# A change to a kernel

A Trainium2 kernel in raw Bass. Each change is traced through the code before it is run; then its result is given, and at the end why.

## The inputs

From the reference program:

~~~python
kernel_name = 'mk_conv_seq_d2_conv_nhwc384_r2_1a9451'
~~~

The reference program's inputs, by name, type and shape:

~~~text
x: float32 [8, 32, 32, 192]
L0_conv_w1: float32 [32, 17, 8, 24, 24, 2]
L0_conv_b1: float32 [32, 17, 8, 24, 2]
L0_conv_norm1_w: float32 [192]
L0_conv_norm1_b: float32 [192]
L0_conv_norm2_w: float32 [192]
L0_conv_norm2_b: float32 [192]
L0_conv_mlp_w1: float32 [192, 768]
L0_conv_mlp_b1: float32 [768]
L0_conv_mlp_w2: float32 [768, 192]
L0_conv_mlp_b2: float32 [192]
L1_conv_norm1_scale: float32 [192]
L1_conv_norm1_bias: float32 [192]
L1_conv_Wu: float32 [192, 192]
L1_conv_bu: float32 [192]
L1_conv_Wg: float32 [192, 192]
L1_conv_bg: float32 [192]
L1_conv_A: float32 [192, 192]
L1_conv_norm2_scale: float32 [192]
L1_conv_norm2_bias: float32 [192]
L1_conv_mlp_w1: float32 [192, 768]
L1_conv_mlp_b1: float32 [768]
L1_conv_mlp_w2: float32 [768, 192]
L1_conv_mlp_b2: float32 [192]
~~~

## The kernel

This version passes the check below. Parts that the changes do not touch are left out, as marked.

~~~python
import itertools
from contextlib import ExitStack
import numpy as np
import concourse.bass as bass
from concourse import mybir
F32 = mybir.dt.float32
F32R = mybir.dt.float32r
ALU = mybir.AluOpType
ACT = mybir.ActivationFunctionType
P = 128
B, H, W, C = 8, 32, 32, 192
WF = W // 2 + 1
NB, BS = 8, 24
HID = 4 * C
TOK = B * H * W
NT = TOK // P
TPB = NT // B
HH = P // W
HALF = C // 2
NH = NB // 2
NG = WF // 2
GT = 4
NGRP = NT // GT
GTOK = GT * P
MT = HID // P
C1 = C - P
STEPS = 8
EPS0, EPS1 = 1e-5, 1e-6
def dft_tables():
    h = np.arange(H)
    th = 2 * np.pi * np.outer(h, h) / H
    co, si = np.cos(th) / np.sqrt(H), np.sin(th) / np.sqrt(H)
    fw, iw = np.zeros((W, W)), np.zeros((W, W))
    for k in range(W // 2):
        fw[:, 2 * k] = co[:, k]
        iw[2 * k, :] = co[k] * (1 if k == 0 else 2)
        if k:
            fw[:, 2 * k + 1] = -si[:, k]
            iw[2 * k + 1, :] = -2 * si[k]
    fw[:, 1], iw[1, :] = co[:, W // 2], co[W // 2]
    eye = np.eye(HH)
    fwd_w, inv_w = np.kron(eye, fw), np.kron(eye, iw)
    fc = np.block([[co, -si], [si, co]])
    ic = np.block([[co, si], [-si, co]])
    z = np.zeros((2 * H, 2 * H))
    fwd_h = np.block([[fc, z], [z, fc]])
    inv_h = np.block([[ic, z], [z, ic]])
    fwd_h0 = np.zeros((P, 3 * 2 * H))
    fwd_h0[0:H, 0:2 * H] = fc[0:H]
    fwd_h0[2 * H:, 2 * H:4 * H] = fc
    fwd_h0[H:2 * H, 4 * H:] = fc[0:H]
    return [a.astype(np.float32) for a in (fwd_w, inv_w, fwd_h, fwd_h0, inv_h)]
def block_ones():
    s = np.zeros((NH, 2, NH, B, 2 * H))
    for n in range(NH):
        s[n, 0, n] = 1
    return s.reshape(NH, -1).astype(np.float32)
def passed(eng, sem, value):
    if not isinstance(value, int) or value > 0:
        eng.wait_ge(sem, value)
def words(tile_):
    return itertools.cycle([tile_[:, k:k + 1] for k in range(tile_.shape[1])])
def held(nc, dve, scratch, sem, value):
    passed(dve, sem, value)
    nc.vector.memset(next(scratch), 0.0)
def rolled(eng, count, body, head=1, tail=2):
    for i in range(head):
        body(i)
    with eng.Fori(head, count - tail) as i:
        body(i)
    for i in range(count - tail, count):
        body(i)
def build(nc, t, out):
    ctx = ExitStack()
    with ctx:
        X = ctx.enter_context(nc.sbuf_tensor("X", [P, NT, C], F32))
        mv = ctx.enter_context(nc.sbuf_tensor("mv", [P, NT, 2], F32))
        ident = ctx.enter_context(nc.sbuf_tensor("ident", [P, P], F32))
        F1 = nc.dram_tensor("rows_spectrum", [W, H, B, C], F32, kind="Internal").ap()
        F2 = nc.dram_tensor("rows_mixed", [B, H, W, C], F32, kind="Internal").ap()
        fourier(nc, t, X, F1, F2)
        with nc.sbuf_tensor("XS", [P, NT, C], F32) as XS:
            inverse_rows(nc, t, X, XS, mv, ident, F2)
            mlp(nc, t, "L0_conv_", "norm2_w", "norm2_b", ACT.Gelu, EPS0, XS, X, mv, ident, None)
        gated_scan(nc, t, X, mv, ident)
        mlp(nc, t, "L1_conv_", "norm2_scale", "norm2_bias", ACT.Gelu_apprx_tanh, EPS1, X, X, mv, ident, out)
def fourier(nc, t, X, F1, F2):
    with ExitStack() as ctx:
        def sb(name, shape, dt=F32):
            return ctx.enter_context(nc.sbuf_tensor(name, shape, dt))
        def sem(name):
            return ctx.enter_context(nc.semaphore(name))
        fwd_w = sb("fwd_w", [P, P])
        fwd_h = sb("fwd_h", [P, P])
        fwd_h0 = sb("fwd_h0", [P, 6 * H])
        inv_h = sb("inv_h", [P, P])
        gamma = sb("gamma", [HALF, 2])
        beta = sb("beta", [HALF, 2])
        dc = sb("dc", [HALF, 2])
        st = sb("st", [P, TPB, 6])
        mvb = sb("mvb", [P, TPB, 2])
        scratch = words(sb("scratch", [P, 16]))
        sd = sb("sd", [P, TPB])
        rs = sb("rs", [P, TPB])
        xn = [sb(f"xn{s}", [P, TPB, C]) for s in range(2)]
        d1 = [sb(f"d1{s}", [P, TPB, C]) for s in range(2)]
        d2 = sb("d2", [P, B, C])
        xh = [sb(f"xh{s}", [HALF, 2, B, 2 * H]) for s in range(2)]
        x16 = [sb(f"x16{s}", [HALF, 2, B, H]) for s in range(2)]
        S = [sb(f"S{s}", [HALF + NH, 2 * NH * B, 2 * H]) for s in range(2)]
        Wt = [sb(f"Wt{s}", [HALF + NH, 2, H, 2 * BS]) for s in range(2)]
        cross = [sb(f"cross{s}", [P, 8, BS]) for s in range(2)]
        Y = sb("Y", [P, H, BS])
        Yt = sb("Yt", [P, BS, H])
        Z = sb("Z", [P, B, 2, HALF])
        d3 = sb("d3", [P, B * C])
        ps = ctx.enter_context(nc.psum_tensor("psF", [P, 8, 512], F32))
        consts, zeroed, ones_in = sem("consts"), sem("zeroed"), sem("ones_in")
        x_in = [sem(f"x_in{s}") for s in range(2)]
        stats, aggr, eps_in, rooted, recip, normed = (sem(n) for n in ("stats", "aggr", "eps_in", "rooted", "recip", "normed"))
        rows_done, d1_done, dc_done = sem("rows_done"), sem("d1_done"), sem("dc_done")
        f1_out = [sem(f"f1_out{s}") for s in range(2)]
        d2_in, hdft, xh_done, k16_dft, k16_done = sem("d2_in"), sem("hdft"), sem("xh_done"), sem("k16_dft"), sem("k16_done")
        s_in = [sem(f"s_in{s}") for s in range(2)]
        w_in = [sem(f"w_in{s}") for s in range(2)]
        mixed, crossed, summed, turned, relu = sem("mixed"), sem("crossed"), sem("summed"), sem("turned"), sem("relu")
        inv_done, d3_done, f2_out = sem("inv_done"), sem("d3_done"), sem("f2_out")
        x_v = t["x"].rearrange("b (t hh) w c -> b (hh w) t c", hh=HH)
        f1_w = F1.rearrange("k (t hh) b c -> hh b k t c", hh=HH)
        f1_r = F1.rearrange("(g q) h b c -> g (q h) (b c)", q=4)
        f2_w = F2.rearrange("b h k c -> k h b c")
        w_v = t["L0_conv_w1"].rearrange("h k (s n) i o r -> s k (n i) h (o r)", s=2)
        b_v = t["L0_conv_b1"].rearrange("h k (s n) o r -> s k n h (o r)", s=2)
        N_CONST = 4 + 4
        UNITS = 2 * (NG + 1)
        block = ctx.enter_context(nc.Block())
        def load_weights(eng, g, s, bins=2):
            for k in range(bins):
                eng.dma_start(Wt[s][0:HALF, k], w_v[s, 2 * g + k]).then_inc(w_in[s], 16)
                eng.dma_start(Wt[s][HALF:HALF + NH, k], b_v[s, 2 * g + k]).then_inc(w_in[s], 16)
        def expand(eng, s, src, bins=2):
            for n in range(NH):
                rows = slice(n * BS, (n + 1) * BS)
                dst = S[s][rows].rearrange("p (r n b) f -> p r n b f", r=2, n=NH)[:, :, n, :, 0:bins * H]
                if bins == 2:
                    eng.dma_start(dst, src[rows]).then_inc(s_in[s], 16)
                else:
                    for r in range(2):
                        eng.dma_start(dst[:, r], src[rows, r]).then_inc(s_in[s], 16)
        @block.sync
        def _(sp):
            sp.dma_start(fwd_w[:, :], t["fwd_w"]).then_inc(consts, 16)
            sp.dma_start(fwd_h[:, :], t["fwd_h"]).then_inc(consts, 16)
            sp.dma_start(fwd_h0[:, :], t["fwd_h0"]).then_inc(consts, 16)
            sp.dma_start(inv_h[:, :], t["inv_h"]).then_inc(consts, 16)
            for s in range(2):
                sp.dma_start(gamma[:, s:s + 1], t["L0_conv_norm1_w"].rearrange("(s c o) -> s c o", s=2, o=1)[s]).then_inc(consts, 16)
                sp.dma_start(beta[:, s:s + 1], t["L0_conv_norm1_b"].rearrange("(s c o) -> s c o", s=2, o=1)[s]).then_inc(consts, 16)
            def image(i, s):
                b = 2 * i + s
                passed(sp, x_in[s], 16 * i)
                sp.dma_start(X[:, bass.ds(b * TPB, TPB), :], x_v[b]).then_inc(x_in[s], 16)
            def store_rows(i, s):
                b = 2 * i + s
                sp.wait_ge(d1_done, (b + 1) * 4)
                for hh in range(HH):
                    sp.dma_start(f1_w[hh, b], d1[s][hh * W:(hh + 1) * W]).then_inc(f1_out[s], 16)
            for s in range(2):
                image(0, s)
            with sp.Fori(1, B // 2) as i:
                for s in range(2):
                    image(i, s)
                    store_rows(i - 1, s)
            for s in range(2):
                store_rows(B // 2 - 1, s)
            for s in range(2):
                sp.wait_ge(f1_out[s], 16 * HH * B // 2)
            def spectrum_rows(g):
                sp.dma_start(d2[:, :, :], f1_r[g]).then_inc(d2_in, 16)
            def store_mixed(g):
                sp.wait_ge(d3_done, 4 * (g + 1))
                for q in range(4):
                    if not (isinstance(g, int) and g == 0 and q == 1):
                        sp.dma_start(f2_w[4 * g + q], d3[q * H:(q + 1) * H, :].rearrange("p (b c) -> p b c", b=B)).then_inc(f2_out, 16)
            spectrum_rows(0)
            sp.wait_ge(zeroed, 3)
            for s in range(2):
                sp.dma_start(S[s][HALF:HALF + NH].rearrange("p a f -> p (a f)"), t["block_ones"]).then_inc(ones_in, 16)
            for s in range(2):
                sp.wait_ge(xh_done, 4 * (s + 1))
                expand(sp, s, xh[s])
            sp.wait_ge(k16_dft, 2)
            spectrum_rows(1)
            def group(g, last=False):
                for s in range(2):
                    sp.wait_ge(mixed, 4 * (2 * g + s + 1))
                    if last:
                        load_weights(sp, g + 1, s, 1)
                        expand(sp, s, x16[s], 1)
                    else:
                        load_weights(sp, g + 1, s)
                        sp.wait_ge(xh_done, 4 * (2 * (g + 1) + s + 1))
                        expand(sp, s, xh[s])
                    if s == 0 and not (isinstance(g, int) and g == 0):
                        store_mixed(g - 1)
                if not last and not (isinstance(g, int) and g == NG - 2):
                    sp.wait_ge(hdft, 2 * 2 * (g + 2))
                    spectrum_rows(g + 2)
            group(0)
            group(1)
            with sp.Fori(2, NG - 2) as g:
                group(g)
            group(NG - 2)
            group(NG - 1, True)
            store_mixed(NG - 1)
            sp.wait_ge(d3_done, 4 * (NG + 1))
            sp.dma_start(f2_w[1], d3[0:H, :].rearrange("p (b c) -> p b c", b=B)).then_inc(f2_out, 16)
            sp.wait_ge(f2_out, 16 * 4 * NG)
        @block.gpsimd
        def _(pool):
            nc.gpsimd.memset(S[0][:, :, :], 0.0).then_inc(zeroed, 1)
        @block.scalar
        def _(act):
            for s in range(2):
                load_weights(act, 0, s)
            def root(b):
                act.wait_ge(eps_in, b + 1)
                nc.scalar.activation(sd[:, :], mvb[:, :, 1], ACT.Sqrt).then_inc(rooted, 1)
            def rows_out(i, s):
                b = 2 * i + s
                for q in range(4):
                    act.wait_ge(rows_done, 4 * b + q + 1)
                    if q == 0:
                        passed(act, f1_out[s], 16 * HH * i)
                    nc.scalar.activation(d1[s][:, 2 * q:2 * q + 2, :],
                                         ps[:, 4 * s + q, 0:2 * C].rearrange("p (t c) -> p t c", t=2),
                                         ACT.Copy).then_inc(d1_done, 1)
            def pair(i, last=False):
                root(2 * i + 1)
                rows_out(i, 0)
                if not last:
                    root(2 * i + 2)
                rows_out(i, 1)
            root(0)
            pair(0)
            with act.Fori(1, B // 2 - 1) as i:
                pair(i)
            pair(B // 2 - 1, True)
            def unit(u, bins=2):
                for j in range(4):
                    act.wait_ge(mixed, 4 * u + j + 1)
                    passed(act, summed, 4 * u + j - 1)
                    v = ps[:, j, 0:8 * 2 * BS].rearrange("p (h o r) -> p h o r", h=8, r=2)
                    for k in range(bins):
                        re, im = 2 * k * H, (2 * k + 1) * H
                        nc.scalar.activation(cross[j % 2][re:re + H], v[im:im + H, :, :, 1], ACT.Copy,
                                             scale=-1.0).then_inc(crossed, 1)
                        nc.scalar.activation(cross[j % 2][im:im + H], v[re:re + H, :, :, 1],
                                             ACT.Copy).then_inc(crossed, 1)
            unit(0)
            with act.Fori(1, 2 * NG) as u:
                unit(u)
            for u in range(2 * NG, UNITS):
                unit(u, 1)
        @block.vector
        def _(dve):
            nc.vector.memset(S[1][:, :, :], 0.0).then_inc(zeroed, 1)
            nc.vector.memset(Y[:, :, :], 0.0).then_inc(zeroed, 1)
            dve.wait_ge(consts, 16 * N_CONST)
            nc.vector.tensor_scalar(dc[:, :], beta[:, :], float(np.sqrt(H * W)), None, ALU.mult).then_inc(dc_done, 1)
            def measure(i, s):
                b = 2 * i + s
                dve.wait_ge(x_in[s], 16 * (i + 1))
                held(nc, dve, scratch, aggr, TPB * b)
                for k in range(TPB):
                    nc.vector.bn_stats(st[:, k, :], X[:, b * TPB + k, :]).then_inc(stats, 1)
                passed(dve, normed, TPB * b)
                held(nc, dve, scratch, stats, TPB * (b + 1))
                for k in range(TPB):
                    nc.vector.bn_aggr(mvb[:, k, :], st[:, k, :]).then_inc(aggr, 1)
                dve.wait_ge(aggr, TPB * (b + 1))
                nc.vector.tensor_scalar(mvb[:, :, 1], mvb[:, :, 1], EPS0, None, ALU.add).then_inc(eps_in, 1)
            def normalise(i, s):
                b = 2 * i + s
                dve.wait_ge(rooted, b + 1)
                nc.vector.reciprocal(rs[:, :], sd[:, :]).then_inc(recip, 1)
                dve.wait_ge(recip, b + 1)
                passed(dve, rows_done, 4 * (b - 1))
                for k in range(TPB):
                    nc.vector.tensor_scalar(xn[s][:, k, :], X[:, b * TPB + k, :], mvb[:, k, 0:1], rs[:, k:k + 1],
                                            ALU.subtract, ALU.mult).then_inc(normed, 1)
            def pair(i):
                for s in range(2):
                    measure(i, s)
                    normalise(i, s)
            pair(0)
            with dve.Fori(1, B // 2) as i:
                pair(i)
            def channels_out(u, s, g0=False):
                for q in range(2):
                    dve.wait_ge(hdft, 2 * u + q + 1)
                    if q == 0 and not g0:
                        dve.wait_ge(s_in[s], 16 * NH * (u // 2 if isinstance(u, int) else (u - s) // 2))
                    v = ps[0:HALF, 4 + q, :].rearrange("p (b k r h) -> p r b k h", b=4, k=2, r=2)
                    for r in range(2):
                        nc.vector.tensor_scalar(
                            xh[s][:, r, 4 * q:4 * q + 4, :].rearrange("p b (k h) -> p b k h", k=2),
                            v[:, r], gamma[:, s:s + 1], None, ALU.mult).then_inc(xh_done if not g0 else k16_done, 1)
            for s in range(2):
                channels_out(s, s, True)
                dve.wait_ge(k16_done, 7 * s + 4)
                dve.wait_ge(dc_done, 1)
                nc.vector.tensor_scalar(xh[s][:, 0, :, 0], xh[s][:, 0, :, 0], dc[:, s:s + 1], None,
                                        ALU.add).then_inc(xh_done, 4)
                dve.wait_ge(k16_dft, s + 1)
                v = ps[0:HALF, 6 + s, :].rearrange("p (b r h) -> p r b h", b=B, r=2)
                for r in range(2):
                    nc.vector.tensor_scalar(x16[s][:, r], v[:, r], gamma[:, s:s + 1], None,
                                            ALU.mult).then_inc(k16_done, 1)
                if s == 0:
                    nc.vector.tensor_scalar(dc[:, 0:1], dc[:, 0:1], 1.0, None, ALU.mult).then_inc(k16_done, 1)
            def unit(u, s, g, bins=2):
                for j in range(4):
                    dve.wait_ge(crossed, (16 * u + 4 * (j + 1)) if bins == 2 else
                                16 * 2 * NG + 8 * (u - 2 * NG) + 2 * (j + 1))
                    if j == 0:
                        passed(dve, turned, u)
                    v = ps[:, j, 0:8 * 2 * BS].rearrange("p (h o r) -> p h o r", h=8, r=2)
                    n = 2 * H * bins
                    nc.vector.tensor_tensor(Y[0:n, 8 * j:8 * j + 8, :], v[0:n, :, :, 0], cross[j % 2][0:n],
                                            ALU.add).then_inc(summed, 1)
                dve.wait_ge(summed, 4 * (u + 1))
                passed(dve, relu, u)
                nc.vector.transpose(Yt[:, :, :], Y[:, :, :].rearrange("p h o -> p o h")).then_inc(turned, 1)
                dve.wait_ge(turned, u + 1)
                passed(dve, inv_done, 4 * g)
                nc.vector.tensor_scalar(
                    Z[:, :, s, :].rearrange("p b (n o) -> p b n o", n=NH),
                    Yt[:, :, :].rearrange("p o (n b) -> p b n o", n=NH), 0.0, None, ALU.max).then_inc(relu, 1)
            def inverse_out(g):
                for j in range(4):
                    dve.wait_ge(inv_done, 4 * g + j + 1)
                    if j == 0:
                        passed(dve, f2_out, 16 * (4 * g - 1))
                    nc.vector.tensor_copy(d3[:, 384 * j:384 * j + 384], ps[:, 6 + j % 2, 0:384]).then_inc(d3_done, 1)
            def group(g):
                for s in range(2):
                    if not (isinstance(g, int) and g == NG - 1):
                        channels_out(2 * (g + 1) + s, s)
                    if s == 0 and not (isinstance(g, int) and g == 0):
                        inverse_out(g - 1)
                    unit(2 * g + s, s, g)
            group(0)
            group(1)
            with dve.Fori(2, NG - 1) as g:
                group(g)
            group(NG - 1)
            inverse_out(NG - 1)
            for s in range(2):
                unit(2 * NG + s, s, NG, 1)
            for j in range(4):
                dve.wait_ge(inv_done, 4 * NG + j + 1)
                if j == 0:
                    dve.wait_ge(f2_out, 16 * (4 * NG - 1))
                nc.vector.tensor_copy(d3[0:H, 384 * j:384 * j + 384], ps[0:H, 6 + j % 2, 0:384]).then_inc(d3_done, 1)
        @block.tensor
        def _(pe):
            pe.wait_ge(consts, 16 * N_CONST)
            def rows(i, s):
                b = 2 * i + s
                for q in range(4):
                    pe.wait_ge(normed, TPB * b + 2 * q + 2)
                    if q == 0:
                        passed(pe, d1_done, 4 * (b - 1))
                    pe.matmul(ps[:, 4 * s + q, 0:2 * C], fwd_w[:, :],
                              xn[s][:, 2 * q:2 * q + 2, :].rearrange("p t c -> p (t c)"),
                              start=True, stop=True).then_inc(rows_done, 1)
            for s in range(2):
                rows(0, s)
            with pe.Fori(1, B // 2) as i:
                for s in range(2):
                    rows(i, s)
            def columns(u, s, g):
                if s == 0:
                    pe.wait_ge(d2_in, 16 * (g + 1))
                for q in range(2):
                    if isinstance(g, int) and g == 0:
                        table = fwd_h0[:, 0:4 * H]
                        passed(pe, k16_done, 7 * s)
                    else:
                        table = fwd_h[:, :]
                        pe.wait_ge(xh_done, 4 * (u - 1) + 2 * q + 2)
                    for b in range(4):
                        mm = pe.matmul(ps[0:HALF, 4 + q, P * b:P * b + P],
                                       d2[:, 4 * q + b, HALF * s:HALF * s + HALF], table, start=True, stop=True)
                    mm.then_inc(hdft, 1)
            pe.wait_ge(d1_done, 4 * B)
            for s in range(2):
                columns(s, s, 0)
                for b in range(B):
                    mm = pe.matmul(ps[0:HALF, 6 + s, 2 * H * b:2 * H * b + 2 * H],
                                   d2[:, b, HALF * s:HALF * s + HALF], fwd_h0[:, 4 * H:], start=True, stop=True)
                mm.then_inc(k16_dft, 1)
            def products(u, s, g, bins=2):
                pe.wait_ge(s_in[s], 16 * NH * (g + 1) if bins == 2 else 16 * NH * (NG + 2))
                pe.wait_ge(w_in[s], 64 * (g + 1) if bins == 2 else 64 * NG + 32)
                if isinstance(g, int) and g == 0:
                    pe.wait_ge(ones_in, 32)
                for j in range(4):
                    passed(pe, summed, 4 * (u - 1) + j + 1)
                    for hl in range(8):
                        for k in range(bins):
                            h = 8 * j + hl
                            mm = pe.matmul(ps[2 * H * k:2 * H * k + 2 * H, j, 48 * hl:48 * hl + 48],
                                           S[s][:, :, k * H + h], Wt[s][:, k, h, :], start=True, stop=True)
                    mm.then_inc(mixed, 1)
            def inverse(g, rows=P, width=P):
                pe.wait_ge(relu, 2 * (g + 1))
                z = Z[0:rows].rearrange("p b s c -> p (b s c)")
                for j in range(4):
                    passed(pe, d3_done, 4 * g + j - 1)
                    pe.matmul(ps[0:width, 6 + j % 2, 0:384], inv_h[0:rows, 0:width], z[:, 384 * j:384 * j + 384],
                              start=True, stop=True).then_inc(inv_done, 1)
            def group(g):
                for s in range(2):
                    products(2 * g + s, s, g)
                    if not (isinstance(g, int) and g == NG - 1):
                        columns(2 * (g + 1) + s, s, g + 1)
                    if s == 0 and not (isinstance(g, int) and g == 0):
                        inverse(g - 1)
            pe.wait_ge(k16_done, 13)
            group(0)
            group(1)
            with pe.Fori(2, NG - 1) as g:
                group(g)
            group(NG - 1)
            inverse(NG - 1)
            for s in range(2):
                products(2 * NG + s, s, NG, 1)
            inverse(NG, 2 * H, H)
def inverse_rows(nc, t, X, XS, mv, ident, F2):
    with ExitStack() as ctx:
        def sb(name, shape, dt=F32):
            return ctx.enter_context(nc.sbuf_tensor(name, shape, dt))
        def sem(name):
            return ctx.enter_context(nc.semaphore(name))
        inv_w = sb("inv_w", [P, P])
        d4 = [sb(f"d4{s}", [P, TPB, C]) for s in range(2)]
        st = sb("st2", [P, TPB, 6])
        mvb = sb("mvb2", [P, TPB, 2])
        scratch = words(sb("scratch2", [P, 16]))
        filed = sem("i_filed")
        ps = ctx.enter_context(nc.psum_tensor("psI", [P, 8, 512], F32))
        consts = sem("i_consts")
        d4_in = [sem(f"d4_in{s}") for s in range(2)]
        rows_done, xs_done, stats, aggr, added = (sem(n) for n in ("i_rows", "i_xs", "i_stats", "i_aggr", "i_added"))
        f2_v = F2.rearrange("b (t hh) k c -> b (hh k) t c", hh=HH)
        block = ctx.enter_context(nc.Block())
        @block.sync
        def _(sp):
            sp.dma_start(inv_w[:, :], t["inv_w"]).then_inc(consts, 16)
            sp.dma_start(ident[:, :], t["ident"]).then_inc(consts, 16)
            def image(i, s):
                passed(sp, rows_done, 4 * (2 * i + s - 1))
                sp.dma_start(d4[s][:, :, :], f2_v[2 * i + s]).then_inc(d4_in[s], 16)
            for s in range(2):
                image(0, s)
            with sp.Fori(1, B // 2) as i:
                for s in range(2):
                    image(i, s)
            sp.wait_ge(consts, 32)
        @block.tensor
        def _(pe):
            pe.wait_ge(consts, 32)
            def image(i, s):
                pe.wait_ge(d4_in[s], 16 * (i + 1))
                passed(pe, xs_done, 4 * (2 * i + s - 1))
                for q in range(4):
                    pe.matmul(ps[:, 4 * s + q, 0:2 * C], inv_w[:, :],
                              d4[s][:, 2 * q:2 * q + 2, :].rearrange("p t c -> p (t c)"),
                              start=True, stop=True).then_inc(rows_done, 1)
            for s in range(2):
                image(0, s)
            with pe.Fori(1, B // 2) as i:
                for s in range(2):
                    image(i, s)
        @block.scalar
        def _(act):
            with act.Fori(0, B // 2) as i:
                for s in range(2):
                    b = 2 * i + s
                    for q in range(4):
                        act.wait_ge(rows_done, 4 * b + q + 1)
                        nc.scalar.activation(XS[:, bass.ds(b * TPB + 2 * q, 2), :],
                                             ps[:, 4 * s + q, 0:2 * C].rearrange("p (t c) -> p t c", t=2),
                                             ACT.Copy).then_inc(xs_done, 1)
        @block.vector
        def _(dve):
            dve.wait_ge(consts, 32)
            def image(b):
                passed(dve, aggr, TPB * b)
                for k in range(TPB):
                    if k % 2 == 0:
                        held(nc, dve, scratch, xs_done, 4 * b + k // 2 + 1)
                    nc.vector.bn_stats(st[:, k, :], XS[:, b * TPB + k, :]).then_inc(stats, 1)
                passed(dve, filed, b)
                held(nc, dve, scratch, stats, TPB * (b + 1))
                for k in range(TPB):
                    nc.vector.bn_aggr(mvb[:, k, :], st[:, k, :]).then_inc(aggr, 1)
                dve.wait_ge(aggr, TPB * (b + 1))
                nc.vector.tensor_scalar(mv[:, bass.ds(b * TPB, TPB), :], mvb[:, :, :], 1.0, None,
                                        ALU.mult).then_inc(filed, 1)
            image(0)
            with dve.Fori(1, B) as b:
                image(b)
        @block.gpsimd
        def _(pool):
            with pool.Fori(0, B) as b:
                pool.wait_ge(xs_done, 4 * (b + 1))
                nc.gpsimd.tensor_tensor(X[:, bass.ds(b * TPB, TPB), :], X[:, bass.ds(b * TPB, TPB), :],
                                        XS[:, bass.ds(b * TPB, TPB), :], ALU.add).then_inc(added, 1)
def split_weights(nc, act, dve_side, raw_hi_lo, loaded, count, hi_done, lo_done):
    eng, side = act, dve_side
    for n, (raw, hi, lo) in enumerate(raw_hi_lo):
        if side == "hi":
            if n == 0:
                eng.wait_ge(loaded, count)
            nc.scalar.activation(hi, raw, ACT.Copy).then_inc(hi_done, 1)
        else:
            eng.wait_ge(hi_done, n + 1)
            nc.vector.tensor_tensor(lo, raw, hi.bitcast(F32), ALU.subtract).then_inc(lo_done, 1)
def mlp(nc, t, pre, wname, bname, gelu, eps, SRC, X, mv, ident, out):
    with ExitStack() as ctx:
        def sb(name, shape, dt=F32):
            return ctx.enter_context(nc.sbuf_tensor(pre + name, shape, dt))
        def sem(name):
            return ctx.enter_context(nc.semaphore(pre + name))
# ... lines 538 to 554 left out
        scratch = words(sb("scratch", [P, 16]))
        filed = sem("filed")
        ps = ctx.enter_context(nc.psum_tensor(pre + "ps", [P, 8, 512], F32))
        TB, RB, AB = 0, 2, 4
        (loaded, w_hi, w_lo, eps_in, rooted, recip, normed, tposed, y_done, t_hi, t_lo, fc1, act1, h_hi, h_lo, fc2,
         parted, x_done, stats, aggr, biased) = (sem(n) for n in (
             "loaded", "w_hi", "w_lo", "eps_in", "rooted", "recip", "normed", "tposed", "y_done", "t_hi", "t_lo",
             "fc1", "act1", "h_hi", "h_lo", "fc2", "parted", "x_done", "stats", "aggr", "biased"))
        stored = sem("stored")
        N = NGRP
        col = lambda v, a, b: t[v][a:b].rearrange("(c o) -> c o", o=1)
# ... lines 566 to 580 left out
        def _(sp):
            with nc.allow_non_contiguous_dma(reason="bias columns"):
                for dst, src in loads:
                    sp.dma_start(dst, src).then_inc(loaded, 16)
            if out is not None:
                o_v = out.rearrange("b (t hh) w c -> (hh w) (b t) c", hh=HH)
                def store(i):
                    sp.wait_ge(x_done, GT * (i + 1))
                    sp.dma_start(o_v[:, bass.ds(GT * i, GT), :], X[:, bass.ds(GT * i, GT), :]).then_inc(stored, 16)
                with sp.Fori(0, N) as i:
                    store(i)
                sp.wait_ge(stored, 16 * N)
            sp.wait_ge(loaded, 16 * len(loads))
        @block.gpsimd
        def _(pool):
            pool.wait_ge(loaded, 16 * len(loads))
            with pool.Fori(0, N) as i:
                pool.wait_ge(normed, GT * (i + 1))
                for k in range(GT):
                    nc.gpsimd.tensor_tensor(X[:, GT * i + k, :], X[:, GT * i + k, :], b2[:, :],
                                            ALU.add).then_inc(biased, 1)
        @block.scalar
        def _(act):
            act.wait_ge(eps_in, 1)
            nc.scalar.activation(sd[:, :], sd[:, :], ACT.Sqrt).then_inc(rooted, 1)
            split_weights(nc, act, "hi", splits, loaded, 16 * len(loads), w_hi, w_lo)
            def channels(i):
                for k in range(2):
                    act.wait_ge(tposed, 2 * i + k + 1)
                    passed(act, t_lo, 2 * (i - 1) + k + 1)
                    nc.scalar.activation(y[:, k, :], ps[:, TB + k, :], ACT.Identity, bias=bet[:, k:k + 1],
                                         scale=gam[:, k:k + 1]).then_inc(y_done, 1)
                for k, dst in enumerate((thi, tst)):
                    act.wait_ge(y_done, 2 * i + k + 1)
                    passed(act, fc1, MT * i)
                    nc.scalar.activation(dst[:, :], y[:, k, :], ACT.Copy).then_inc(t_hi, 1)
            def hidden(i, m):
                n = MT * i + m
                act.wait_ge(fc1, n + 1)
                passed(act, h_lo, n - 2)
                nc.scalar.activation(hf[:, m % 3, :], ps[:, RB + m % 2, :], gelu,
                                     bias=b1[:, m:m + 1]).then_inc(act1, 1)
            def high(i, m):
                n = MT * i + m
                act.wait_ge(act1, n + 1)
                if m == 0:
                    passed(act, fc2, GT * i)
                nc.scalar.activation(hhi[:, m, :], hf[:, m % 3, :], ACT.Copy).then_inc(h_hi, 1)
            def group(i):
                channels(i)
                for m in range(MT):
                    hidden(i, m)
                    if m:
                        high(i, m - 1)
                high(i, MT - 1)
            rolled(act, N, group, 1, 0)
        @block.vector
        def _(dve):
            nc.vector.tensor_scalar(sd[:, :], mv[:, :, 1], eps, None, ALU.add).then_inc(eps_in, 1)
            dve.wait_ge(rooted, 1)
            nc.vector.reciprocal(rs[:, :], sd[:, :]).then_inc(recip, 1)
            dve.wait_ge(recip, 1)
            def normalise(i):
                passed(dve, tposed, 2 * i)
                for k in range(GT):
                    n = GT * i + k
                    for to, fr in ((slice(0, C), slice(0, C)), (slice(C, 2 * P), slice(P, C))):
                        ins = nc.vector.tensor_scalar(xn[:, k, to], SRC[:, n, fr], mv[:, n, 0:1],
                                                      rs[:, bass.ds(n, 1)], ALU.subtract, ALU.mult)
                    ins.then_inc(normed, 1)
            normalise(0)
            split_weights(nc, dve, "lo", splits, loaded, 16 * len(loads), w_hi, w_lo)
            def low_channels(i):
                dve.wait_ge(t_hi, 2 * i + 1)
                nc.vector.tensor_tensor(tlo[:, :], y[:, 0, :], thi[:, :].bitcast(F32), ALU.subtract).then_inc(t_lo, 1)
                dve.wait_ge(t_hi, 2 * i + 2)
                nc.vector.tensor_tensor(tst[C1:P, :], y[C1:P, 1, :], tst[C1:P, :].bitcast(F32),
                                        ALU.subtract).then_inc(t_lo, 1)
            def low_hidden(i, m):
                dve.wait_ge(h_hi, MT * i + m + 1)
                nc.vector.tensor_tensor(hlo[:, m, :], hf[:, m % 3, :], hhi[:, m, :].bitcast(F32),
                                        ALU.subtract).then_inc(h_lo, 1)
            def output(i, k):
                n = GT * i + k
                dve.wait_ge(fc2, n + 1)
                dve.wait_ge(biased, n + 1)
                passed(dve, x_done, n - 1)
                nc.vector.tensor_tensor(part[:, k % 2, :], ps[:, AB + k, 0:C], X[:, n, :], ALU.add).then_inc(parted, 1)
                dve.wait_ge(parted, n + 1)
                nc.vector.tensor_tensor(X[:, n, :], ps[:, AB + k, C:2 * C], part[:, k % 2, :],
                                        ALU.add).then_inc(x_done, 1)
            def measure(i, k):
                if out is None:
                    n = GT * i + k
                    if k == 0:
                        passed(dve, aggr, GT * i)
                    held(nc, dve, scratch, x_done, n + 1)
                    nc.vector.bn_stats(st[:, k, :], X[:, n, :]).then_inc(stats, 1)
            def collect(i):
                if out is None:
                    passed(dve, filed, i)
                    held(nc, dve, scratch, stats, GT * (i + 1))
                    for k in range(GT):
                        nc.vector.bn_aggr(mvb[:, k, :], st[:, k, :]).then_inc(aggr, 1)
                    dve.wait_ge(aggr, GT * (i + 1))
                    nc.vector.tensor_scalar(mv[:, bass.ds(GT * i, GT), :], mvb[:, :, :], 1.0, None,
                                            ALU.mult).then_inc(filed, 1)
            def group(i):
                head = isinstance(i, int) and i == 0
                low_channels(i)
                if not (isinstance(i, int) and i == N - 1):
                    normalise(i + 1)
                for m in range(MT):
                    if not head and m < GT:
                        output(i - 1, m)
                    if not head and 1 <= m <= GT:
                        measure(i - 1, m - 1)
                    low_hidden(i, m)
                if not head:
                    collect(i - 1)
# ... lines 701 to 707 left out
        def _(pe):
            pe.wait_ge(w_hi, len(splits))
            def turn(i):
                for k in range(2):
                    passed(pe, y_done, 2 * (i - 1) + k + 1)
                    for j in range(GT):
                        if k == 0:
                            pe.wait_ge(normed, GT * i + j + 1)
                            src = xn[:, j, 0:P]
                        else:
                            src = xn[:, j, P:2 * P]
                        mm = pe.transpose(ps[:, TB + k, P * j:P * j + P], src, ident[:, :])
                    mm.then_inc(tposed, 1)
            def first(i):
                for m in range(MT):
                    n = MT * i + m
                    cut = slice(P * m, P * m + P)
                    passed(pe, act1, n - 1)
                    terms = [(w1h[:, 0, cut], thi), (w1l[:, 0, cut], thi), (w1h[:, 1, cut], tst),
                             (w1l[:, 1, cut], tst), (w1h[:, 0, cut], tlo)]
                    if m == 0:
                        pe.wait_ge(t_hi, 2 * i + 1)
                    for q, (w, x) in enumerate(terms):
                        if m == 0 and q == 2:
                            pe.wait_ge(t_lo, 2 * i + 2)
                        mm = pe.matmul(ps[:, RB + m % 2, :], w, x[:, :], start=(q == 0), stop=(q == 4))
                    mm.then_inc(fc1, 1)
            def second(i):
                passed(pe, x_done, GT * i)
                for m in range(MT):
                    pe.wait_ge(h_lo, MT * i + m + 1)
                    for k in range(GT):
                        cut = slice(P * k, P * k + P)
                        full = (hhi[:, m, cut], w2hl[:, m].rearrange("p a c -> p (a c)"), ps[:, AB + k, 0:2 * C])
                        low = (hlo[:, m, cut], w2hl[:, m, 0, :], ps[:, AB + k, C:2 * C])
                        for n, (x, w, o) in enumerate((full, low) if m == 0 else (low, full)):
                            mm = pe.matmul(o, x, w, start=(m == 0 and n == 0), stop=(m == MT - 1 and n == 1),
                                           skip_group_check=True)
                        if m == MT - 1:
                            mm.then_inc(fc2, 1)
            turn(0)
            pe.wait_ge(w_lo, len(splits))
            first(0)
            def group(i):
                turn(i + 1)
                second(i)
                first(i + 1)
            rolled(pe, N - 1, group, 1, 0)
            second(N - 1)
def gated_scan(nc, t, X, mv, ident):
    pre = "L1_conv_"
    with ExitStack() as ctx:
        def sb(name, shape, dt=F32):
            return ctx.enter_context(nc.sbuf_tensor("sc_" + name, shape, dt))
        def sem(name):
            return ctx.enter_context(nc.semaphore("sc_" + name))
        NSET = NT // (2 * GT)
        raw = sb("raw", [P, 3, 6, P])
        wh, wl = sb("wh", [P, 3, 6, P], F32R), sb("wl", [P, 3, 6, P], F32R)
        U, G, A = 0, 1, 2
# ... lines 768 to 779 left out
        scratch = words(sb("scratch", [P, 16]))
        filed = sem("filed")
        ps = ctx.enter_context(nc.psum_tensor("sc_ps", [P, 8, 512], F32))
        loaded, zeroed, w_hi, w_lo, eps_in, rooted, recip, stats, aggr, turned_back = (sem(n) for n in (
            "loaded", "zeroed", "w_hi", "w_lo", "eps_in", "rooted", "recip", "stats", "aggr", "turned_back"))
        x_done = sem("x_done")
        names = ("normed", "tposed", "y_done", "y_hi", "y_lo", "mm", "u_out", "g_out", "fixed", "mult", "h_done",
                 "h_hi", "h_lo")
        Q = [{n: sem(f"{n}{c}") for n in names} for c in range(2)]
# ... lines 789 to 801 left out
        MM = 3 * (2 + STEPS - 1)
        HL = 3 * (STEPS - 1)
        block = ctx.enter_context(nc.Block())
        @block.sync
        def _(sp):
            sp.wait_ge(zeroed, 1)
            for dst, src in loads:
                sp.dma_start(dst, src).then_inc(loaded, 16)
            sp.wait_ge(loaded, 16 * len(loads))
        @block.gpsimd
        def _(pool):
            nc.gpsimd.memset(raw[:, :, :, :], 0.0).then_inc(zeroed, 1)
        def tile_of(j):
            return 0 if j < 2 else 1
        @block.scalar
        def _(act):
            act.wait_ge(eps_in, 1)
            nc.scalar.activation(sd[:, :], sd[:, :], ACT.Sqrt).then_inc(rooted, 1)
            split_weights(nc, act, "hi", splits, loaded, 16 * len(loads), w_hi, w_lo)
            def channels(i, c):
                q = Q[c]
                for j in range(3):
                    act.wait_ge(q["tposed"], 3 * i + j + 1)
                    k = tile_of(j)
                    nc.scalar.activation(hid[c][:, j, :], ps[:, 3 * c + j, :], ACT.Identity, bias=bet[:, k:k + 1],
                                         scale=gam[:, k:k + 1]).then_inc(q["y_done"], 1)
                for j in range(3):
                    act.wait_ge(q["y_done"], 3 * i + j + 1)
                    nc.scalar.activation(hi[c][:, j, :], hid[c][:, j, :], ACT.Copy).then_inc(q["y_hi"], 1)
            def branch(i, c, dst, bias, func, base, done):
                q = Q[c]
                for j in range(3):
                    act.wait_ge(q["mm"], MM * i + base + j + 1)
                    k = tile_of(j)
                    nc.scalar.activation(dst[c][:, j, :], ps[:, 3 * c + j, :], func,
                                         bias=bias[:, k:k + 1]).then_inc(q[done], 1)
            def high(i, c, s):
                q = Q[c]
                act.wait_ge(q["mm"], MM * i + 3 * (s + 2))
                for j in range(3):
                    if s == 0:
                        act.wait_ge(q["fixed"], 3 * i + j + 1)
                        nc.scalar.activation(hi[c][:, j, :], nfix[c][:, j, :], ACT.Copy,
                                             scale=-1.0).then_inc(q["h_hi"], 1)
                    else:
                        act.wait_ge(q["h_done"], HL * i + 3 * (s - 1) + j + 1)
                        nc.scalar.activation(hi[c][:, j, :], hid[c][:, j, :], ACT.Copy).then_inc(q["h_hi"], 1)
            with act.Fori(0, NSET // 2) as i:
                for c in range(2):
                    channels(i, c)
                for c in range(2):
                    branch(i, c, prod, bu, ACT.Identity, 0, "u_out")
                for c in range(2):
                    branch(i, c, gate, bg, ACT.Sigmoid, 3, "g_out")
                    high(i, c, 0)
                for s in range(1, STEPS - 1):
                    for c in range(2):
                        high(i, c, s)
        @block.vector
        def _(dve):
            nc.vector.tensor_scalar(sd[:, :], mv[:, :, 1], EPS1, None, ALU.add).then_inc(eps_in, 1)
            dve.wait_ge(rooted, 1)
            nc.vector.reciprocal(rs[:, :], sd[:, :]).then_inc(recip, 1)
            dve.wait_ge(recip, 1)
            def normalise(i, c):
                q = Q[c]
                passed(dve, q["tposed"], 3 * i)
                for j in range(GT):
                    for k in range(2):
                        n = (2 * i + c) * 2 * GT + GT * k + j
                        for to, fr in ((slice(P * k, P * k + P), slice(0, P)),
                                       (slice(2 * P + C1 * k, 2 * P + C1 * k + C1), slice(P, C))):
                            ins = nc.vector.tensor_scalar(xn[c][:, j, to], X[:, n, fr], mv[:, n, 0:1],
                                                          rs[:, bass.ds(n, 1)], ALU.subtract, ALU.mult)
                        ins.then_inc(q["normed"], 1)
            for c in range(2):
                normalise(0, c)
            split_weights(nc, dve, "lo", splits, loaded, 16 * len(loads), w_hi, w_lo)
            def low_channels(i, c):
                q = Q[c]
                for j in range(3):
                    dve.wait_ge(q["y_hi"], 3 * i + j + 1)
                    nc.vector.tensor_tensor(lo[c][:, j, :], hid[c][:, j, :], hi[c][:, j, :].bitcast(F32),
                                            ALU.subtract).then_inc(q["y_lo"], 1)
            def fix(i, c):
                q = Q[c]
                for j in range(3):
                    dve.wait_ge(q["u_out"], 3 * i + j + 1)
                    dve.wait_ge(q["g_out"], 3 * i + j + 1)
                    nc.vector.scalar_tensor_tensor(nfix[c][:, j, :], gate[c][:, j, :], 1.0, prod[c][:, j, :],
                                                   ALU.subtract, ALU.mult).then_inc(q["fixed"], 1)
                for j in range(3):
                    dve.wait_ge(q["h_hi"], HL * i + j + 1)
                    nc.vector.scalar_tensor_tensor(lo[c][:, j, :], nfix[c][:, j, :], -1.0, hi[c][:, j, :].bitcast(F32),
                                                   ALU.mult, ALU.subtract).then_inc(q["h_lo"], 1)
            def step(i, c, s):
                q = Q[c]
                def update(j):
                    n = HL * i + 3 * (s - 1) + j + 1
                    dve.wait_ge(q["mm"], MM * i + 3 * (s + 1) + j + 1)
                    nc.vector.tensor_tensor(prod[c][:, j, :], ps[:, 3 * c + j, :], gate[c][:, j, :],
                                            ALU.mult).then_inc(q["mult"], 1)
                    dve.wait_ge(q["mult"], n)
                    nc.vector.tensor_tensor(hid[c][:, j, :], prod[c][:, j, :], nfix[c][:, j, :],
                                            ALU.subtract).then_inc(q["h_done"], 1)
                def low(j):
                    dve.wait_ge(q["h_hi"], HL * i + 3 * s + j + 1)
                    nc.vector.tensor_tensor(lo[c][:, j, :], hid[c][:, j, :], hi[c][:, j, :].bitcast(F32),
                                            ALU.subtract).then_inc(q["h_lo"], 1)
# ... lines 911 to 919 left out
            def finish(i, c):
# ... lines 921 to 938 left out
                dve.wait_ge(aggr, 2 * GT * (m + 1))
                nc.vector.tensor_scalar(mv[:, bass.ds(m * 2 * GT, 2 * GT), :], mvb[:, :, :], 1.0, None,
                                        ALU.mult).then_inc(filed, 1)
            def both(i):
                last = isinstance(i, int) and i == NSET // 2 - 1
# ... lines 944 to 959 left out
            def turn(i, c):
                q = Q[c]
                for j in range(3):
                    for k in range(GT):
                        if j == 0:
                            pe.wait_ge(q["normed"], 2 * GT * i + 2 * k + 2)
                        mm = pe.transpose(ps[:, 3 * c + j, P * k:P * k + P], xn[c][:, k, P * j:P * j + P], ident[:, :])
                    mm.then_inc(q["tposed"], 1)
# ... lines 968 to 1001 left out
                    def ready(j, q=q):
                        if j == 0:
                            pe.wait_ge(q["y_lo"], 3 * i + 3)
# ... lines 1005 to 1007 left out
                    def ready(j, q=q):
                        pe.wait_ge(q["u_out"], 3 * i + j + 1)
# ... lines 1010 to 1013 left out
                        def ready(j, q=q):
                            if j == 0:
                                pe.wait_ge(q["h_lo"], HL * i + 3 * s)
# ... lines 1017 to 1020 left out
_OUT = (B, H, W, C)
def kernel(**inputs):
    import concourse.bacc as _bacc
    from concourse.bass_utils import run_bass_kernel_spmd as _run
    nc = _bacc.Bacc("TRN2", target_bir_lowering=False, num_devices=1)
    arrays = {k: np.ascontiguousarray(v) for k, v in inputs.items()}
    arrays |= dict(zip(("fwd_w", "inv_w", "fwd_h", "fwd_h0", "inv_h"), dft_tables()))
    arrays |= {"block_ones": block_ones(), "ident": np.eye(P, dtype=np.float32)}
    t = {k: nc.dram_tensor(f"in_{k}", a.shape, mybir.dt.from_np(a.dtype), kind="ExternalInput").ap()
         for k, a in arrays.items()}
    out = nc.dram_tensor("out_0", _OUT, F32, kind="ExternalOutput").ap()
# ... lines 1032 to 1035 left out
~~~

## The check

Each version is built for the chip and then run in the instruction-level simulator with its race detector on. The run must end, and the outputs must be finite and agree with the reference within bounds. A version can fail by a data race, a semaphore race, a deadlock, NaN or inf, wrong values, a read of memory that it has not written, or a refusal by the build. The simulator fills memory that was never written with NaN and refuses most reads of bytes that still belong to an earlier tile. The race detector takes semaphore waits and drains, with what follows from them, as order. Queue order serves between TensorE's matmuls and transposes, except in the row-tile case below; on another engine it does not order a compute instruction's write after an earlier compute instruction's read, whatever the distance. It also counts as data races, when nothing orders them, two engines on one PSUM bank and 32-partition quadrant, reads included; two matmuls from different row tiles of one tiling mode into one bank and quadrant; and two Pool instructions in which different Q7 cores both read or both write the same 16 partitions, the cores being counted from each operand's start partition. A wait on an engine's compute instruction covers its earlier compute instructions. Most reads of SBUF or PSUM bytes last written under another tensor's name are refused, padding included.

## Change 1, to the kernel above

~~~diff
--- before.py
+++ after.py
@@ -115,7 +115,7 @@
         Z = sb("Z", [P, B, 2, HALF])
         d3 = sb("d3", [P, B * C])
         ps = ctx.enter_context(nc.psum_tensor("psF", [P, 8, 512], F32))
-        consts, zeroed, ones_in = sem("consts"), sem("zeroed"), sem("ones_in")
+        consts, zeroed, ones_in, row_table = sem("consts"), sem("zeroed"), sem("ones_in"), sem("row_table")
         x_in = [sem(f"x_in{s}") for s in range(2)]
         stats, aggr, eps_in, rooted, recip, normed = (sem(n) for n in ("stats", "aggr", "eps_in", "rooted", "recip", "normed"))
         rows_done, d1_done, dc_done = sem("rows_done"), sem("d1_done"), sem("dc_done")
@@ -131,7 +131,7 @@
         f2_w = F2.rearrange("b h k c -> k h b c")
         w_v = t["L0_conv_w1"].rearrange("h k (s n) i o r -> s k (n i) h (o r)", s=2)
         b_v = t["L0_conv_b1"].rearrange("h k (s n) o r -> s k n h (o r)", s=2)
-        N_CONST = 4 + 4
+        N_CONST = 3 + 4
         UNITS = 2 * (NG + 1)
         block = ctx.enter_context(nc.Block())
         def load_weights(eng, g, s, bins=2):
@@ -149,13 +149,7 @@
                         eng.dma_start(dst[:, r], src[rows, r]).then_inc(s_in[s], 16)
         @block.sync
         def _(sp):
-            sp.dma_start(fwd_w[:, :], t["fwd_w"]).then_inc(consts, 16)
-            sp.dma_start(fwd_h[:, :], t["fwd_h"]).then_inc(consts, 16)
-            sp.dma_start(fwd_h0[:, :], t["fwd_h0"]).then_inc(consts, 16)
-            sp.dma_start(inv_h[:, :], t["inv_h"]).then_inc(consts, 16)
-            for s in range(2):
-                sp.dma_start(gamma[:, s:s + 1], t["L0_conv_norm1_w"].rearrange("(s c o) -> s c o", s=2, o=1)[s]).then_inc(consts, 16)
-                sp.dma_start(beta[:, s:s + 1], t["L0_conv_norm1_b"].rearrange("(s c o) -> s c o", s=2, o=1)[s]).then_inc(consts, 16)
+            sp.dma_start(fwd_w[:, :], t["fwd_w"]).then_inc(row_table, 16)
             def image(i, s):
                 b = 2 * i + s
                 passed(sp, x_in[s], 16 * i)
@@ -218,9 +212,17 @@
             sp.wait_ge(f2_out, 16 * 4 * NG)
         @block.gpsimd
         def _(pool):
-            nc.gpsimd.memset(S[0][:, :, :], 0.0).then_inc(zeroed, 1)
+            for s in range(2):
+                nc.gpsimd.memset(S[s][:, :, :], 0.0).then_inc(zeroed, 1)
+            nc.gpsimd.memset(Y[:, :, :], 0.0).then_inc(zeroed, 1)
         @block.scalar
         def _(act):
+            act.dma_start(fwd_h[:, :], t["fwd_h"]).then_inc(consts, 16)
+            act.dma_start(fwd_h0[:, :], t["fwd_h0"]).then_inc(consts, 16)
+            act.dma_start(inv_h[:, :], t["inv_h"]).then_inc(consts, 16)
+            for s in range(2):
+                act.dma_start(gamma[:, s:s + 1], t["L0_conv_norm1_w"].rearrange("(s c o) -> s c o", s=2, o=1)[s]).then_inc(consts, 16)
+                act.dma_start(beta[:, s:s + 1], t["L0_conv_norm1_b"].rearrange("(s c o) -> s c o", s=2, o=1)[s]).then_inc(consts, 16)
             for s in range(2):
                 load_weights(act, 0, s)
             def root(b):
@@ -264,10 +266,6 @@
                 unit(u, 1)
         @block.vector
         def _(dve):
-            nc.vector.memset(S[1][:, :, :], 0.0).then_inc(zeroed, 1)
-            nc.vector.memset(Y[:, :, :], 0.0).then_inc(zeroed, 1)
-            dve.wait_ge(consts, 16 * N_CONST)
-            nc.vector.tensor_scalar(dc[:, :], beta[:, :], float(np.sqrt(H * W)), None, ALU.mult).then_inc(dc_done, 1)
             def measure(i, s):
                 b = 2 * i + s
                 dve.wait_ge(x_in[s], 16 * (i + 1))
@@ -296,6 +294,8 @@
             pair(0)
             with dve.Fori(1, B // 2) as i:
                 pair(i)
+            dve.wait_ge(consts, 16 * N_CONST)
+            nc.vector.tensor_scalar(dc[:, :], beta[:, :], float(np.sqrt(H * W)), None, ALU.mult).then_inc(dc_done, 1)
             def channels_out(u, s, g0=False):
                 for q in range(2):
                     dve.wait_ge(hdft, 2 * u + q + 1)
@@ -319,7 +319,7 @@
                                             ALU.mult).then_inc(k16_done, 1)
                 if s == 0:
                     nc.vector.tensor_scalar(dc[:, 0:1], dc[:, 0:1], 1.0, None, ALU.mult).then_inc(k16_done, 1)
-            def unit(u, s, g, bins=2):
+            def sums(u, s, bins=2):
                 for j in range(4):
                     dve.wait_ge(crossed, (16 * u + 4 * (j + 1)) if bins == 2 else
                                 16 * 2 * NG + 8 * (u - 2 * NG) + 2 * (j + 1))
@@ -329,6 +329,7 @@
                     n = 2 * H * bins
                     nc.vector.tensor_tensor(Y[0:n, 8 * j:8 * j + 8, :], v[0:n, :, :, 0], cross[j % 2][0:n],
                                             ALU.add).then_inc(summed, 1)
+            def rectify(u, s, g):
                 dve.wait_ge(summed, 4 * (u + 1))
                 passed(dve, relu, u)
                 nc.vector.transpose(Yt[:, :, :], Y[:, :, :].rearrange("p h o -> p o h")).then_inc(turned, 1)
@@ -345,11 +346,12 @@
                     nc.vector.tensor_copy(d3[:, 384 * j:384 * j + 384], ps[:, 6 + j % 2, 0:384]).then_inc(d3_done, 1)
             def group(g):
                 for s in range(2):
+                    sums(2 * g + s, s)
                     if not (isinstance(g, int) and g == NG - 1):
                         channels_out(2 * (g + 1) + s, s)
+                    rectify(2 * g + s, s, g)
                     if s == 0 and not (isinstance(g, int) and g == 0):
                         inverse_out(g - 1)
-                    unit(2 * g + s, s, g)
             group(0)
             group(1)
             with dve.Fori(2, NG - 1) as g:
@@ -357,7 +359,8 @@
             group(NG - 1)
             inverse_out(NG - 1)
             for s in range(2):
-                unit(2 * NG + s, s, NG, 1)
+                sums(2 * NG + s, s, 1)
+                rectify(2 * NG + s, s, NG)
             for j in range(4):
                 dve.wait_ge(inv_done, 4 * NG + j + 1)
                 if j == 0:
@@ -365,7 +368,7 @@
                 nc.vector.tensor_copy(d3[0:H, 384 * j:384 * j + 384], ps[0:H, 6 + j % 2, 0:384]).then_inc(d3_done, 1)
         @block.tensor
         def _(pe):
-            pe.wait_ge(consts, 16 * N_CONST)
+            pe.wait_ge(row_table, 16)
             def rows(i, s):
                 b = 2 * i + s
                 for q in range(4):
@@ -395,6 +398,7 @@
                                        d2[:, 4 * q + b, HALF * s:HALF * s + HALF], table, start=True, stop=True)
                     mm.then_inc(hdft, 1)
             pe.wait_ge(d1_done, 4 * B)
+            pe.wait_ge(consts, 16 * N_CONST)
             for s in range(2):
                 columns(s, s, 0)
                 for b in range(B):
~~~

### Trace

1. Hunks in order.
 - New semaphore `row_table`; `N_CONST` becomes 3 + 4.
 - SP keeps only the `fwd_w` load, now on `row_table`.
 - Pool zeroes `S[0]`, `S[1]` and `Y`, with three increments of `zeroed`.
 - ACT issues the other seven constant loads on `consts`.
 - DVE loses two memsets and moves its `consts` wait and the `dc` computation to after the image pairs.
 - `unit` is split into `sums` (reads banks 0-3 and `cross`, writes `Y`) and `rectify` (`Yt`, `Z`).
 - DVE `group` becomes `sums`, `channels_out`, `rectify`, `inverse_out`.
 - The tail calls `sums` then `rectify`.
 - PE waits `row_table` at the start and `consts` before `columns`.

2. Constants count. ACT issues `fwd_h`, `fwd_h0`, `inv_h`, two `gamma` columns and two `beta` columns: 7 DMAs, 112. `16 * N_CONST` = 112. Both waits ask for the full total, so a partial sum of several DMAs cannot satisfy them. `row_table` has one DMA and one wait at 16. The first reader of `fwd_w` is `rows`, behind it.

3. Do any readers of moved constants come before a wait? `fwd_h0` is read in `columns(s, s, 0)` and in the k16 matmuls, after `pe.wait_ge(consts, 16 * N_CONST)`. `gamma` and `beta` are read by DVE only after its own moved wait. `inv_h` is read later on PE. ACT reads none of them. All are covered.

4. `zeroed` and the memsets. Pool writes `S[0]`, `S[1]` (100 partitions each) and `Y` (128), all float32 SBUF starting at partition 0, so each core keeps its own partitions; GpSimd may write SBUF. The total is 3 and SP waits for 3 before loading `block_ones` and before `expand`. Does the Pool write of `Y` race with the first DVE write in `sums(0, 0)`? DVE waits `crossed` 4, ACT waits `mixed` 1, PE waits `s_in[0]` 64, and those DMAs were issued by SP after `zeroed` 3. The chain orders it, and it also covers the zero-filled half of `Y` that later transposes read.

5. Removing DVE's leading wait. The waits removed with the block are `consts` only; the first DVE work is now `measure(0, 0)`, which has `dve.wait_ge(x_in[s], 16)`. `dc_done` is still waited before the add to `xh`. This closes.

6. Group 0 on DVE, by numbers.
 - `sums(0, 0)` waits `crossed` 4, 8, 12, 16. PE issues `products(0)` after `k16_done` 13, which DVE reached earlier, with each later j needing no `summed`.
 - `channels_out(2, 0)` waits `hdft` 5 and 6. PE `columns(2, 0, 1)` asks `d2_in` 32 (SP `spectrum_rows(1)` is already issued) and `xh_done` 6 and 8, with 8 already present.
 - `rectify(0, 0, 0)` waits `summed` 4; its waits on `relu` and `inv_done` have value 0 and vanish.
 - `sums(1, 1)` then waits `turned` 1, present. `channels_out(3, 1)` waits `hdft` 7 and 8, for which PE needs `xh_done` 10 and 12, given by `channels_out(2, 0)`.
 - `rectify(1, 1, 0)` brings `relu` to 2.
 Group 0 runs to its end.

7. Bank sharing in the new order. PE `products(u+1)` writes bank j only after `summed` 4u + j + 1. DVE reads bank j only after ACT's `crossed` increments for that j. `columns` reuses bank 4 + q after `xh_done` says that the prior read ended. Moving `channels_out` between `sums` and `rectify` touches banks 4 and 5 only. No conflict arises.

8. Group 1, s = 0. PE issues `products(2)`, `columns(4, 0, 2)`, then `inverse(0)`. SP had waited `hdft` 8 and issued `spectrum_rows(2)`, so `d2_in` 48 arrives; `xh_done` 14 and 16 come from `channels_out(3)`. DVE does `sums(2, 0)` and `channels_out(4, 0)`. Then comes `rectify(2, 0, 1)`: `summed` 12 and `relu` 2 are present, the transpose runs, and `turned` reaches 3. Next is `passed(dve, inv_done, 4 * g)`, that is `inv_done` ≥ 4.

9. Who supplies `inv_done` 4? `inverse(0)` first waits `relu` 2, present. Its loop has `passed(pe, d3_done, 4 * g + j - 1)` with g = 0:
 - j = 0: -1, no wait; bank 6, `inv_done` 1.
 - j = 1: 0, no wait; bank 7, `inv_done` 2.
 - j = 2: `d3_done` ≥ 1.
 - j = 3: `d3_done` ≥ 2.
 The two banks are reused, so the third matmul needs the first copy out of bank 6.

10. Who supplies `d3_done` 1? The only increments are the `tensor_copy` in `inverse_out` and the one in the DVE tail. `inverse_out(0)` now stands after `rectify(2, 0, 1)` in the same group, and DVE waits inside that call. Before the change, `inverse_out(g - 1)` preceded the whole `unit`, so both copies came before the `inv_done` wait. Now DVE waits for `inv_done` 4 with the value at 2, and PE waits for `d3_done` 1 with the value at 0. Neither can move.

11. Could another engine free the pair? SP reaches `store_mixed(0)`, waiting `d3_done` 4, and stops too. ACT finishes unit 2 and waits for `mixed` 13, which PE must give after `inverse(0)`. Pool has nothing left. The cycle does not depend on timing, since group(1) is reached on every schedule.

12. Remaining places. The tail calls `inverse_out(NG - 1)` before `rectify(2 * NG, ...)`, which waits `inv_done` 4·NG, so that order would work; it is never reached. `sums` before the last `channels_out` adds no other cycle.

13. Weighing. The moved loads, memsets and bank uses close on their waits, and no race is found in the printed lines before group 1. The one fault is the cycle between `inv_done` ≥ 4 on DVE and `d3_done` ≥ 1 on PE, certain on every schedule. The forecast is that the simulator stops with all engines blocked.

Verdict before the run: it deadlocks (chance of passing: 2 in 100).

### Result

The version deadlocked.

~~~text
DeadlockException: Deadlock detected!
simulate(): machine quiescent with 18 timeline(s) still parked — deadlock:
  Core 0: DVE waits for PE, PE waits for DVE.
  The program has branches, so an instruction said to be still to come may never run.
  Core 0: DVE is stuck at I-1013 (TensorScalarPtr, kernel.py:338): inv_done (Sem131) is 2 and must be >= 4. PE I-1617 (Matmult, kernel.py:426) would add 1, but PE is stuck at it; 17 more instructions would add to it.
  Core 0: PE is stuck at I-1617 (Matmult, kernel.py:426): d3_done (Sem132) is 0 and must be >= 1. DVE I-1015 (TensorCopy, kernel.py:346) would add 1, but comes 1 instruction after I-1013, where DVE is stuck; 19 more instructions would add to
~~~

## Trying a fix

Steps 9 and 10 found it: DVE's I-1013 is the Z write in `rectify`, with `inv_done` 2 of 4, and PE's I-1617 is `inverse(0)` at j = 2, with `d3_done` 0 of 1. `inverse_out(g - 1)` must precede `rectify`; the message's end is cut.

~~~diff
--- before.py
+++ after.py
@@ -350,7 +350,7 @@
                     if not (isinstance(g, int) and g == NG - 1):
                         channels_out(2 * (g + 1) + s, s)
-                    rectify(2 * g + s, s, g)
                     if s == 0 and not (isinstance(g, int) and g == 0):
                         inverse_out(g - 1)
+                    rectify(2 * g + s, s, g)
             group(0)
             group(1)
~~~

`inverse(g - 1)` needs `relu` 2g, complete before group g, so both copies that its third and fourth matmuls need can run before DVE asks for `inv_done` 4g. `sums` and `channels_out` keep their early places. The new order could meet SP through `f2_out`, but `store_mixed(g - 2)` rests on work from group g - 1. No counts or buffers change. A fault hidden after group 1 is the remaining, small risk. Chance of passing: 93 in 100.

The patched version passed the check.

The run confirms that the order now reaches the end without deadlock or race; the patched version was not run on a chip. The patch cures the cycle and keeps both waits. It gives up the place of the unit's transpose ahead of the four copies at s = 0; `sums` and `channels_out` keep theirs. Calling `inverse_out(g - 1)` between that transpose and the `inv_done` wait would also break the cycle.

## Why change 1 failed

Each engine runs its queue in order, so a wait must not stand before the instruction on which its own increments depend. Before the change, the call of `inverse_out(g - 1)` ahead of `unit` protected these lines. A chip would hang too (not run); the Trainium skill's page on debugging hangs names unsatisfiable semaphore waits as a cause.

The trace in hindsight. The forecast was right, and by the true cause. Steps 8 to 10 decided it, and they hold. Recounted and sound: `N_CONST` 7 gives 112; `xh_done` 14 and 16; `summed` 12; `d2_in` 48; SP held at `d3_done` 4; ACT at `mixed` 13.

One clause is false: step 4 speaks of a zero-filled half of `Y` that later transposes read. With `bins` 2, `sums` writes `Y[0:n]` with n = 2 * H * bins = 128 over all 32 values of h, so the zeros are gone before the first transpose, and both tail transposes read the sums of unit 2 * NG - 1 in the upper half. The slip does not touch the verdict.

The pass of the patched version bears out, for the simulator, what steps 2 to 7 concluded on the moved constants, the Pool memsets and the banks, and the tail order in step 12. The deciding steps rest on printed lines.

To carry over. When work on one engine is reordered around a wait for all of a producer's steps, check whether that producer reuses fewer buffers than it has steps, here two PSUM banks for four matmuls. If so, those copies on the waiting engine that free a buffer for the producer's later steps must come before the wait.
